# A change to a kernel

A Trainium2 kernel in raw Bass. Each change is traced through the code before it is run; then its result is given, and at the end why.

## The inputs

From the reference program:

~~~python
kernel_name = 'mk_macaron_d2_jaxref_r8_340bd6'
~~~

The reference program's inputs, by name, type and shape:

~~~text
L0_attn_x: float32 [2, 512, 256]
L0_attn_W_in: float32 [1024, 256]
L0_attn_conv_w: float32 [512, 4]
L0_attn_conv_b: float32 [512]
L0_attn_W_x: float32 [160, 512]
L0_attn_W_dt: float32 [512, 128]
L0_attn_b_dt: float32 [512]
L0_attn_A_log: float32 [512, 16]
L0_attn_Dp: float32 [512]
L0_attn_W_out: float32 [256, 512]
L0_ffn_W1: float32 [1024, 256]
L0_ffn_W2: float32 [256, 1024]
L0_ffn_W3: float32 [1024, 256]
L1_attn_Wq: float32 [256, 256]
L1_attn_bq: float32 [256]
L1_attn_Wk: float32 [256, 256]
L1_attn_bk: float32 [256]
L1_attn_Wv: float32 [256, 256]
L1_attn_bv: float32 [256]
L1_attn_Wo: float32 [256, 256]
L1_attn_bo: float32 [256]
L1_ffn_gate_w: float32 [8, 256]
L1_ffn_w1: float32 [8, 256, 176]
L1_ffn_w2: float32 [8, 176, 256]
L1_ffn_w3: float32 [8, 256, 176]
L1_ffn_sw1: float32 [256, 176]
L1_ffn_sw2: float32 [176, 256]
L1_ffn_sw3: float32 [256, 176]
~~~

## The kernel

This version passes the check below. Parts that the changes do not touch are left out, as marked.

~~~python
import concourse.bass as bass
from concourse import mybir
from contextlib import ExitStack
import numpy as np
F32 = mybir.dt.float32
BF16 = mybir.dt.bfloat16
F32R = mybir.dt.float32r
ALU = mybir.AluOpType
ACT = mybir.ActivationFunctionType
AX = mybir.AxisListType
P = 128
NB, T, D = 2, 512, 256
TC, DC = T // P, D // P
FH = 1024
FM = FH // P
DI, DS, DTR, DCONV = 512, 16, 128, 4
EC = DI // P
NE, EH = 8, 176
RC = NE * EH // P
MH = (NE + 1) * EH
# ... lines 21 to 57 left out
HEAD = 4
# ... lines 59 to 63 left out
FFN0, MAMBA, FFN1, MOE0, ATTN, MOE1 = range(6)
FFN_WORDS = 6 * DC * FH
# ... lines 66 to 101 left out
def turn(stage, b):
    return {(ATTN, 0): 8, (MOE1, 0): 9, (ATTN, 1): 10, (MOE1, 1): 11}.get((stage, b), 2 * stage + b)
# ... lines 104 to 108 left out
def build(nc, x, W_in, conv_w, conv_b, W_x, W_dt, b_dt, A_log, Dp, W_out, W1, W2, W3, Wq, bq, Wk, bk,
          Wv, bv, Wo, bo, gate_w, w1, w2, w3, sw1, sw2, sw3, const_f, const_b, aux_q, aux_k, out):
    ctx = ExitStack()
    with ctx:
# ... lines 113 to 121 left out
        xnT_hi, xnT_lo = xnT[:, 0:NB * DC * T], xnT[:, NB * DC * T:]
# ... lines 123 to 127 left out
        gateT = sb("gateT", 2 * DC * NE, F32R)
# ... lines 129 to 143 left out
        PS = ctx.enter_context(nc.psum_tensor("PS", [P, 8 * 512], F32))
# ... lines 145 to 147 left out
        def bank(i, n=1):
            return PS[:, i * 512:(i + n) * 512]
        def cut(region, at, n, dt=F32):
# ... lines 151 to 167 left out
        W1T, a = halves(a, DC * FH)
        W3T, a = halves(a, DC * FH)
# ... lines 170 to 199 left out
        w2_raw, a = cut(shared, a, DC * FH)
        w2_mix, a = cut(shared, a, DC * FH)
        w2_raw2, a = cut(shared, a, DC * FH)
# ... lines 203 to 272 left out
        xnT_high, xnT_ev = sem("xnT_high"), sem("xnT_ev")
        down_done, resid_done = sem("down_done"), sem("resid_done")
# ... lines 275 to 278 left out
        S = {}
        S[FFN0] = S[FFN1] = stage_sems(FFN0, ("up", "silu", "prod", "used"))
        for st in (MOE0, MOE1):
            S[st] = stage_sems(st, ("up", "silu", "prod", "high", "hid", "used", "score", "sig", "sigt",
                                    "comb", "combt", "combT", "cb", "mixed"))
        S[MAMBA] = stage_sems(MAMBA, ("xp", "z", "ini", "tap", "xc", "zs", "dt", "dtT", "bc", "part", "left", "dl", "abs",
                                      "e", "ln", "u", "sp", "dx", "dx_p", "B", "crows", "cst", "cld0", "cld1",
                                      "dA", "mul", "scan", "hc", "ys", "yr", "yf0", "yf"))
        F = {n: sem(f"side_{n}") for n in ("up", "lin", "hid", "used", "down", "res", "hid_late")}
        SIDE_STAGE, SIDE_BATCH = (FFN0, FFN1), (1, 0)
# ... lines 289 to 293 left out
        S[ATTN] = stage_sems(ATTN, ("qkv", "ev", "cast", "rest", "vt", "vtok", "wroteq0", "wroteq1", "wrotek0",
                                    "wrotek1", "stacked0", "stacked1", "stacked2", "stacked3", "s1", "max",
                                    "mparts", "mt", "mrows", "mstacked0", "mstacked1",
                                    "s2", "sm", "p", "v4", "av", "o4", "ot", "otok", "oT_up", "oT", "rc", "vz", "bo"))
# ... lines 298 to 312 left out
        HEADED = {"DVE": [resid_done, S[MAMBA]["mul"], S[MAMBA]["scan"], S[ATTN]["max"], S[ATTN]["otok"]]
                  + [S[st]["prod"] for st in (FFN0, MOE0, MOE1)] + [S[st]["hid"] for st in (MOE0, MOE1)],
                  "ACT": [S[ATTN]["p"], S[ATTN]["o4"]], "POOL": [S[MAMBA]["hc"]],
                  "PE": [S[MAMBA]["ys"], S[ATTN]["av"], S[ATTN]["ot"]]
                  + [S[st]["used"] for st in (FFN0, MOE0, MOE1)]}
# ... lines 318 to 327 left out
        def add_softplus(eng, b, c, step):
            pos, low = softplus_buffers(b, c)
            dt_, x_, o = delta_of[b][c], xc_of[b][c], dx[:, c * T:(c + 1) * T]
            if step == 0:
                return eng.tensor_tensor(low, low, dt_, ALU.subtract)
            if step == 1:
                return eng.tensor_tensor(low, pos, low, ALU.subtract)
            if step == 2:
                return eng.tensor_tensor(dt_, low, o, ALU.add)
            return eng.tensor_tensor(o, dt_, x_, ALU.mult)
        class TensorProgram:
            def __init__(self, pe):
                self.pe = pe
            def prepare(self):
                pe = self.pe
                pe.wait_ge(ld["const"], 16)
                for n, (name, group, dst) in enumerate(PREP_FIRST):
                    pe.wait_ge(ld[PREP_LOAD[name]], PREP_COUNT[name])
                    if n >= 4:
                        pe.wait_ge(prep_ev, n - 3)
                        pe.wait_ge(prep_low, n - 3)
                    self.transpose_group(bank(PREP_BANKS[n]), group).then_inc(prep_tr, 1)
                self.norm_transposes(1)
                pe.wait_ge(prep_ev, len(PREP_FIRST) - 2)
                pe.wait_ge(prep_low, len(PREP_FIRST) - 2)
                pe.wait_ge(ld["const_b"], 16)
            def transpose_group(self, o, group):
                for at, width, src in group:
                    last = nc.tensor.transpose(o[0:src.shape[1], at:at + width], src, ident[0:width, 0:width])
                return last
            def prepare_w2(self):
                pe = self.pe
                pe.wait_ge(w2_mixed, 6)
                pe.wait_ge(xnT_ev, 2)
                for g in range(FM // 2):
                    if g >= 2:
                        pe.wait_ge(w2_ev, g - 1)
                    for j in range(2):
                        for k in range(DC):
                            src = w2_mix[:, k * FH + (2 * g + j) * P:k * FH + (2 * g + j + 1) * P]
                            last = nc.tensor.transpose(side_bank(g)[:, (2 * j + k) * P:(2 * j + k + 1) * P], src,
                                                       ident[:, :])
                    last.then_inc(w2_up, 1)
                for g in range(FM // 2):
                    pe.wait_ge(w2_ev, g + 1 if g else 3)
                    if g == 1:
                        pe.wait_ge(w2_ev, 4)
                    if g >= 2:
                        pe.wait_ge(had_ev, g - 1)
                    nc.tensor.matmul(side_bank(g), hadamard, w2_raw2[:, g * 512:(g + 1) * 512],
                                     start=True, stop=True).then_inc(had_up, 1)
            def prepare_rest(self, m, i):
                pe = self.pe
                for n in rest_groups(m, i):
                    name, group, _ = PREP_REST[n]
                    pe.wait_ge(ld[PREP_LOAD[name]], PREP_COUNT[name])
                    if n < 2:
                        pe.wait_ge(had_ev, FM // 2)
                    else:
                        pe.wait_ge(prep_ev, len(PREP_FIRST) + n - 1)
                        pe.wait_ge(prep_low, len(PREP_FIRST) + REST_LOWS[n - 2])
                    self.transpose_group(side_bank(n), group).then_inc(prep_tr, 1)
            def product(self, o, lhs, rhs, start, stop):
                for i, (l, r) in enumerate(((1, 0), (0, 1), (0, 0))):
                    last = nc.tensor.matmul(o, lhs[l], rhs[r], start=(start and i == 0), stop=(stop and i == 2))
                return last
            def norm_transpose(self, k, ch, at=7):
                pe = self.pe
                pe.wait_ge(xn_done, k)
                if at == 7:
                    pe.wait_ge(xnT_ev, 2 * (k - 1) + ch)
                for tc in range(TC):
                    last = nc.tensor.transpose(bank(at)[:, tc * P:(tc + 1) * P],
                                               xn_tok[:, tc * D + ch * P:tc * D + (ch + 1) * P], ident[:, :])
                last.then_inc(xnT_tr, 1)
            def idle_products(self, at, count):
                for _ in range(count):
                    nc.tensor.matmul(bank(at), ident_b[:, :], zero_b[:, :], start=True, stop=True)
            def norm_transposes(self, k):
                for ch in range(DC):
                    self.norm_transpose(k, ch)
            def input_product(self, o, w, at, rows, stride, b):
                for k in range(DC):
                    cols_ = slice(k * stride + at, k * stride + at + rows)
                    x_ = bass.ds(b * DC * T + k * T, T)
# ... lines 413 to 418 stand in the diff
                for tc in range(TC):
                    o = bank(5 + tc // 2)[:, (tc % 2) * D:(tc % 2 + 1) * D]
                    for i, (rows, lhs, rhs) in enumerate(chunks):
                        last = nc.tensor.matmul(o, lhs[0:rows, tc * P:(tc + 1) * P], rhs[0:rows, :],
                                                start=(i == 0), stop=(i == len(chunks) - 1))
                last.then_inc(down_done, 1)
            def open_output(self, it):
                self.pe.wait_ge(resid_done, HEAD + it)
                for j in range(2):
                    nc.tensor.matmul(bank(5 + j), ident_b[:, :], zero_b[:, :], start=True, stop=False)
            def down_chunk(self, s, b, count, p, rows, w2, at):
                self.pe.wait_ge(s["hid"], HEAD + b * count + p + 1)
                hi, lo = ring[p % RING]
                for tc in range(TC):
                    t = slice(tc * P, (tc + 1) * P)
                    last = self.product(bank(5 + tc // 2)[:, (tc % 2) * D:(tc % 2 + 1) * D],
                                        (hi[0:rows, t], lo[0:rows, t]),
                                        (w2[0][0:rows, at:at + D], w2[1][0:rows, at:at + D]),
                                        False, p == count - 1 and tc % 2 == 1)
                last.then_inc(s["used"] if p < count - 1 else down_done, 1)
            def plain_chunk(self, s, r, m):
                self.pe.wait_ge(s["prod"], HEAD + r * FM + m + 1)
                for tc in range(TC):
                    last = nc.tensor.matmul(bank(5 + tc // 2)[:, (tc % 2) * D:(tc % 2 + 1) * D],
                                            hidden[m % RING][:, tc * P:(tc + 1) * P], W2T[:, m * D:(m + 1) * D],
                                            start=False, stop=(m == FM - 1 and tc % 2 == 1))
                last.then_inc(s["used"] if m < FM - 1 else down_done, 1)
            def side_up(self, b, i, r):
                pe, f = self.pe, F
                it = 2 * SIDE_STAGE[b] + SIDE_BATCH[b]
                h, pair = divmod(i, 4)
                m = 2 * pair + r % 2
                if r == 0:
                    pe.wait_ge(xnT_ev, 2 * it + 2)
                    pe.wait_ge(f["lin"], b * UNITS + i)
                    if b:
                        pe.wait_ge(S[MAMBA]["zs"], 6 + EC)
                w, o = ((W1T, bank(SIDE_GATE)), (W3T, bank(SIDE_LIN)))[r // 2]
                o = o[:, (r % 2) * D:(r % 2 + 1) * D]
                for k in range(DC):
                    cols_ = slice(k * FH + m * P, k * FH + (m + 1) * P)
                    at = SIDE_BATCH[b] * DC * T + k * T + h * 2 * P
                    last = self.product(o, (w[0][:, cols_], w[1][:, cols_]),
                                        (xnT_hi[:, at:at + 2 * P], xnT_lo[:, at:at + 2 * P]), k == 0, k == DC - 1)
                if r == 3:
                    last.then_inc(f["up"], 1)
            def side_down(self, b, i, r):
                pe, f = self.pe, F
                h, pair = divmod(i, 4)
                m = 2 * pair + r
                if pair == 0 and r == 0:
                    if h:
                        pe.wait_ge(f["res"], b + 1)
                    elif b:
                        pe.wait_ge(resid_done, HEAD + 2)
                    else:
                        pe.wait_ge(resid_done, HEAD + 1)
                        pe.wait_ge(S[MAMBA]["zs"], EC)
                    nc.tensor.matmul(bank(SIDE_OUT), ident_b[:, :], zero_b[:, :], start=True, stop=False)
                pe.wait_ge(*side_done(b, i, "hid"))
                for tc in range(2):
                    t = slice(r * 2 * P + tc * P, r * 2 * P + (tc + 1) * P)
                    last = nc.tensor.matmul(bank(SIDE_OUT)[:, tc * D:(tc + 1) * D], hidden[i % RING][:, t],
                                            W2T[:, m * D:(m + 1) * D], start=False,
                                            stop=(pair == 3 and r == 1 and tc == 1))
                if r == 1:
                    last.then_inc(f["used"] if pair < 3 else f["down"] if h == 0 else down_done, 1)
            def side_piece(self, b, n):
                for i in range(UNITS):
                    if up_start(i) <= n <= up_end(i):
                        return self.side_up(b, i, n - up_start(i))
                    if down_start(i) <= n <= down_end(i):
                        return self.side_down(b, i, n - down_start(i))
# ... lines 492 to 504 stand in the diff
                        if preparing:
                            self.prepare_rest(m, 1)
                    if m in (FM - 1, FM):
                        if preparing:
                            pe.wait_ge(prep_ev, len(PREP_FIRST) + len(PREP_REST))
                            pe.wait_ge(prep_low, len(PREP_FIRST) + REST_LOWS[-1])
                        self.norm_transpose(it + 2, m - (FM - 1), at=(7, 4)[m - (FM - 1)])
                    if preparing and m == 1:
                        pe.wait_ge(prep_ev, len(PREP_FIRST))
                        pe.wait_ge(prep_low, len(PREP_FIRST))
                    if m == 2:
                        self.open_output(it)
                    if m >= 2:
                        if preparing:
                            pe.wait_ge(had_ev, FM // 2)
                        self.plain_chunk(s, r, m - 2)
                    if preparing and m == 1:
                        self.prepare_w2()
                    if preparing:
                        self.prepare_rest(m, 2)
            def head_projection(self, b, i, at, evacuated):
                pe, s = self.pe, S[ATTN]
                kind, c = HEAD_PARTS[i]
                pe.wait_ge(xnT_ev, 2 * (2 * ATTN + b) + 2)
                pe.wait_ge(s["ev"], b * 6 + evacuated)
                self.input_product(bank(at), (WkT, WqT, WvT)[kind], c * P, P, D, b).then_inc(s["qkv"], 1)
            def head_values(self, b, c, at, evacuated):
                pe, s = self.pe, S[ATTN]
                pe.wait_ge(s["ev"], b * 6 + evacuated)
                pe.wait_ge(s["vtok"], b * DC + c)
                for tc in range(TC):
                    last = nc.tensor.transpose(bank(at)[:, tc * P:(tc + 1) * P], v32[c][:, tc * P:(tc + 1) * P],
                                               ident[:, :])
                last.then_inc(s["vt"], 1)
            def late_head(self, p, point):
                if p == 4:
                    self.norm_transpose(2 * ATTN + 1, point)
                if p in (5, 6, 7):
                    i = 2 * (p - 5) + point
                    self.head_projection(0, i, LATE_BANKS[i], i)
                if p == 8:
                    self.head_values(0, point, 7, 6)
            def early_head(self):
                for i in range(4):
                    self.head_projection(1, i, EARLY_BANKS[i], 0)
                for ch in range(DC):
                    self.norm_transpose(2 * MOE1 + 1, ch, at=5 + ch)
                for i in (4, 5):
                    self.head_projection(1, i, EARLY_BANKS[i], i - 3)
# ... lines 554 to 568 stand in the diff
                    nc.tensor.matmul(bank(4), expert_b[0:3 * NE, m * P:(m + 1) * P], combT[0:3 * NE, :],
                                     start=True, stop=True).then_inc(s["cb"], 1)
                for p in range(MM + 2):
                    if p < MM:
                        m = MOE_ORDER[p]
                        rows = LAST_ROWS if m == MM - 1 else P
                        if p in (0, 2, 3):
                            pe.wait_ge(s["prod"], HEAD + b * MM + max(p - 1, 0))
                        if p > 3:
                            pe.wait_ge(s["mixed"], b * RC + p - 3)
                        if early and p == 1:
                            pe.wait_ge(S[ATTN]["ev"], 6 + 6)
                        if (st, b) == (MOE0, 0):
                            pe.wait_ge(moe_up, p + 1)
                        self.input_product(bank(p % 2)[0:rows, :], w1h, m * P, rows, MH, b)
                        self.input_product(bank(2 + p % 2)[0:rows, :], w3h, m * P, rows, MH, b)\
                            .then_inc(s["up"], 1)
                    if p in (MM - 2, MM - 1) and (st, b) == (MOE0, 0):
                        self.norm_transpose(it + 2, p - (MM - 2))
                    if late:
                        self.late_head(p, 0)
                    if early and p in (0, 1):
                        self.head_values(1, p, 4, 5 + p)
                    if p == 0:
                        pe.wait_ge(s["sig"], b + 1)
                        for tc in range(TC):
                            last = nc.tensor.matmul(bank(7)[:, tc * NE:(tc + 1) * NE],
                                                    sigT[0:NE, tc * P:(tc + 1) * P], ident[0:NE, 0:NE],
                                                    start=True, stop=True)
                        last.then_inc(s["sigt"], 1)
                    if p == 2:
                        self.open_output(turn(st, b))
                    if p == 3:
                        pe.wait_ge(s["comb"], b + 1)
                        parts = route[:, COMB_AT:COMB_AT + TC * 3 * NE // 2].bitcast(BF16)
                        for tc in range(TC):
                            last = nc.tensor.transpose(bank(7)[0:3 * NE, :].bitcast(BF16)[:, tc * P:(tc + 1) * P],
                                                       parts[:, tc * 3 * NE:(tc + 1) * 3 * NE], ident_b[:, :])
                        last.then_inc(s["combt"], 1)
                        if early:
                            pe.wait_ge(S[ATTN]["vtok"], 2 * DC)
                        broadcast_weight(2, MOE_ORDER[2])
                    if 3 < p < MM:
                        broadcast_weight(p, m)
                    if p >= 2:
                        d = MOE_ORDER[p - 2]
                        if (st, b) == (MOE0, 0):
                            pe.wait_ge(moe_down, p - 1)
                        self.down_chunk(s, b, MM, p - 2, LAST_ROWS if d == MM - 1 else P, (w2_hi, w2_lo), d * D)
                    if p == 3:
                        broadcast_weight(p, m)
                    if late:
                        self.late_head(p, 1)
            def mamba_input(self, b, c):
                pe, s = self.pe, S[MAMBA]
                pe.wait_ge(xnT_ev, 2 * (2 * MAMBA + b) + 2)
                if c == EC - 1:
                    if b:
                        pe.wait_ge(s["tap"], tap_at(1, 0, 0))
                    else:
                        pe.wait_ge(resid_done, HEAD + 1)
                self.input_product(bank(XP_BANKS[b][c]), WinT, c * P, P, 2 * DI, b).then_inc(s["xp"], 1)
            def mamba_gate(self, b, c):
                self.input_product(bank(Z_BANKS[b][c]), WinT, (EC + c) * P, P, 2 * DI, b)\
                    .then_inc(S[MAMBA]["z"], 1)
            def mamba_output(self, b, c):
                pe = self.pe
                if c < 2:
                    pe.wait_ge(S[MAMBA]["yf0"], b + 1)
                else:
                    pe.wait_ge(S[MAMBA]["yf"], b * 2 + c - 1)
                for tc in range(TC):
                    last = nc.tensor.matmul(bank(MAMBA_OUT[b][tc // 2])[:, (tc % 2) * D:(tc % 2 + 1) * D],
                                            zs[:, c * T + tc * P:c * T + (tc + 1) * P],
                                            WoutT[:, c * D:(c + 1) * D], start=False,
                                            stop=(c == EC - 1 and tc % 2 == 1))
                if c == EC - 1:
                    last.then_inc(down_done, 1)
            def open_state_output(self, b):
                for j in range(2):
# ... lines 649 to 781 left out
            def attention(self, b):
                pe, s, it = self.pe, S[ATTN], 2 * ATTN + b
                def scores_by_query(first, end, quad, before):
                    with pe.Fori(first, end) as g:
                        for qc in range(TC):
                            n = (qc + 1) * P
                            pe.wait_ge(s["max"], HEAD + b * 32 + g * 4 + qc - 3)
                            if qc == 2 and first == 0:
                                pe.wait_ge(resid_done, HEAD + turn(ATTN, b))
# ... lines 791 to 794 left out
                            for j in range(2):
                                o = bank(2 * qc + j)
                                nc.tensor.matmul(o[:, 0:n], q_stack[0:MAX_ROW, bass.ds((g * 2 + j) * T + qc * P, P)],
                                                 k_stack[0:MAX_ROW, bass.ds((g * 2 + j) * T, n)],
# ... lines 799 to 929 left out
        class ScalarProgram:
# ... lines 931 to 963 left out
            def norm_evacuate(self, k, target, chunks=range(DC), banks=(7, 7)):
                for ch in chunks:
                    self.act.wait_ge(xnT_tr, 2 * (k - 1) + ch + 1)
                    nc.scalar.activation(xnT_hi[:, bass.ds(target * DC * T + ch * T, T)], bank(banks[ch]), ACT.Copy)\
                        .then_inc(xnT_high, 1)
# ... lines 969 to 981 left out
            def norm_scale(self, k):
# ... lines 983 to 985 left out
                for tc in range(TC):
                    x_ = xn_tok[:, tc * D:(tc + 1) * D]
                    last = nc.scalar.activation(x_, x_, ACT.Copy, scale=stats[:, 40 + tc:41 + tc])
# ... lines 989 to 1015 left out
            def ffn(self, st, b):
                act, s, it = self.act, S[st], 2 * st + b
                r, preparing = int(st == FFN1), st == FFN0
                nc.scalar.preload_act_table(ACT.Silu)
                if st == FFN1:
# ... lines 1021 to 1040 left out
            def head_evacuate(self, b, i, at):
# ... lines 1042 to 1044 left out
                cs = slice(c * T, (c + 1) * T)
# ... lines 1046 to 1082 left out
            def early_head(self):
# ... lines 1084 to 1086 left out
                self.norm_sd(2 * MOE1 + 1, loaded=True)
                for i in (2, 3):
                    self.head_evacuate(1, i, EARLY_BANKS[i])
                self.norm_evacuate(2 * MOE1 + 1, 0, banks=(5, 6))
                for i in (4, 5):
                    self.head_evacuate(1, i, EARLY_BANKS[i])
            def moe(self, st, b):
                act, s, it = self.act, S[st], 2 * st + b
                late, early = (st, b) == (MOE0, 1), (st, b) == (MOE1, 0)
# ... lines 1096 to 1099 left out
                if (st, b) == (MOE1, 1):
# ... lines 1101 to 1103 left out
                act.wait_ge(s["score"], b + 1)
                nc.scalar.activation(sigT[0:NE, :], bank(7)[0:NE, :], ACT.Exp, scale=-1.0).then_inc(s["sig"], 1)
# ... lines 1106 to 1113 left out
                for p in range(2, MM + 1):
                    if p == MM // 2 and (st, b) == (MOE0, 0):
# ... lines 1116 to 1122 left out
                    if p == 3:
                        act.wait_ge(s["combt"], b + 1)
                        nc.scalar.activation(combT[0:3 * NE, :], bank(7)[0:3 * NE, :].bitcast(BF16)[:, 0:T],
                                             ACT.Copy).then_inc(s["combT"], 1)
                    self.high(s, b, MM, p - 1, rows(p - 1))
                    if p in (MM - 2, MM - 1) and (st, b) == (MOE0, 0):
# ... lines 1129 to 1141 left out
            def mamba_silu(self, b, c):
                act, s = self.act, S[MAMBA]
                act.wait_ge(s["tap"], tap_at(b, c, 0))
                x_ = xc_of[b][c]
                nc.scalar.activation(x_, x_, ACT.Silu).then_inc(s["xc"], 1)
# ... lines 1147 to 1318 left out
        class VectorProgram:
# ... lines 1320 to 1369 left out
            def rows_of_x(self, b):
                return [x_tok[:, bass.ds((b * TC + tc) * D, D)] for tc in range(TC)]
# ... lines 1372 to 1403 left out
            def norm_low(self, k, target, chunks=range(DC), banks=(7, 7)):
                for ch in chunks:
                    self.dve.wait_ge(xnT_high, 2 * (k - 1) + ch + 1)
                    x_ = bass.ds(target * DC * T + ch * T, T)
                    nc.vector.tensor_tensor(xnT_lo[:, x_], bank(banks[ch]), xnT_hi[:, x_], ALU.subtract)\
                        .then_inc(xnT_ev, 1)
            def residual(self, it, b, scale, banks=(5, 6)):
                dve = self.dve
                dve.wait_ge(down_done, it + 1)
                for h in range(2):
                    r = x_tok[:, bass.ds((b * TC + 2 * h) * D, 2 * D)]
                    last = nc.vector.scalar_tensor_tensor(r, bank(banks[h]), scale, r, ALU.mult, ALU.add)
                last.then_inc(resid_done, 1)
                dve.wait_ge(resid_done, HEAD + it + 1)
# ... lines 1418 to 1438 left out
            def side_residual(self, b, h):
# ... lines 1440 to 1444 left out
                nc.vector.scalar_tensor_tensor(r, bank(SIDE_OUT), 0.5, r, ALU.mult, ALU.add)\
                    .then_inc(f["res"] if h == 0 else resid_done, 1)
                if h:
                    dve.wait_ge(resid_done, HEAD + it + 1)
            def ffn(self, st, b):
                s, it = S[st], 2 * st + b
                r, preparing = int(st == FFN1), st == FFN0
                if st == FFN1:
                    self.norm_low(it + 1, 1, banks=(4, 5))
                for p in range(FM + 1):
# ... lines 1455 to 1462 left out
                    if st == FFN1 and p == 0:
# ... lines 1464 to 1484 left out
            def moe(self, st, b):
                dve, s, it = self.dve, S[st], 2 * st + b
                late, early = (st, b) == (MOE0, 1), (st, b) == (MOE1, 0)
# ... lines 1488 to 1492 left out
                if (st, b) == (MOE1, 1):
# ... lines 1494 to 1500 left out
                for p in range(2, MM + 1):
                    if p == MM // 2 and (st, b) == (MOE0, 0):
# ... lines 1503 to 1513 left out
                    if p in (MM - 2, MM - 1) and (st, b) == (MOE0, 0):
# ... lines 1515 to 1519 left out
                self.residual(turn(st, b), b, 0.5)
            def route_weights(self, s, b, between):
                dve, v = self.dve, nc.vector
                n = TC * NE
                score, weight = route[:, 0:n], route[:, n:2 * n]
                rank, rest = route[:, 2 * n:3 * n], route[:, 3 * n:4 * n]
                total = route[:, 4 * n:4 * n + TC]
                above = route[:, 256:256 + n * NE]
                equal = route[:, 512:512 + n * NE]
                def grid(t):
                    return t.rearrange("p (t e f) -> p t e f", t=TC, e=NE)
                s3 = score.rearrange("p (t e) -> p t e", t=TC)
                other = s3.unsqueeze(2).broadcast_to([P, TC, NE, NE])
                own = s3.unsqueeze(3).broadcast_to([P, TC, NE, NE])
                dve.wait_ge(s["sigt"], b + 1)
                self.link(v.tensor_scalar_add(score, bank(7)[:, 0:n], 1.0))
                self.link(v.reciprocal(score, score))
# ... lines 1537 to 1539 left out
                self.link(v.tensor_tensor(eq, eq, lower.unsqueeze(1).broadcast_to([P, TC, NE * NE]), ALU.mult))
                self.link(v.tensor_tensor(above, above, equal, ALU.add))
                self.link(v.reduce_sum(rank, above.rearrange("p (a f) -> p a f", f=NE), AX.X))
                between()
                self.link(v.scalar_tensor_tensor(weight, rank, 1.5, score, ALU.is_lt, ALU.mult))
# ... lines 1545 to 1549 left out
                self.link(v.tensor_tensor(w3d, w3d, total.unsqueeze(2).broadcast_to([P, TC, NE]), ALU.mult))
# ... lines 1551 to 1571 left out
            def mamba(self, b):
# ... lines 1573 to 1579 left out
                def add_skip(half, of=b):
                    dve.wait_ge(s["ys"], HEAD + of * STEPS + (half + 1) * DS)
                    for j in range(2):
                        x_ = xc_of[of][2 * half + j]
                        v.scalar_tensor_tensor(x_, x_, c_D[:, 2 * half + j:2 * half + j + 1],
# ... lines 1585 to 1650 left out
                if b == 1:
                    self.side_prod(1, UNITS - 1)
                    add_skip(1)
                    for j in range(2):
                        c = slice((2 + j) * T, (3 + j) * T)
# ... lines 1656 to 1661 left out
            def attention(self, b):
                dve, v, s, it = self.dve, nc.vector, S[ATTN], 2 * ATTN + b
                v4 = v_four.rearrange("p (k j e) -> p k j e", k=TC, j=4)
                def maxima(half):
                    with dve.Fori(half * HH // 2, (half + 1) * HH // 2) as g:
                        for n, qc in enumerate(((0, 1, 2, 3), (0, 2, 1, 3))[half]):
# ... lines 1668 to 1670 left out
                            v.reduce_max(m_all.rearrange("p (h c) -> p h c", c=TC)[:, bass.ds(g * 2, 2), qc],
# ... lines 1672 to 1681 left out
                def load_values(hq):
                    dve.wait_ge(s["vtok"], b * DC + DC)
                    dve.wait_ge(s["av"], HEAD + b * NH + hq * 4)
                    v.tensor_copy(v4[:, :, :, 0:HD],
                                  v_tok.rearrange("p (k f) -> p k f", k=TC)[:, :, bass.ds(hq * 4 * HD, 4 * HD)]
                                  .rearrange("p k (j e) -> p k j e", j=4)).then_inc(s["v4"], 1)
                def divide(hq):
# ... lines 1689 to 1692 left out
                    v.tensor_tensor(o_tok.rearrange("p (t f) -> p t f", t=TC)[:, :, bass.ds(hq * 4 * HD, 4 * HD)]
# ... lines 1694 to 1736 left out
        for name, rows, width, dst in (("W1", FH, D, W1T), ("W3", FH, D, W3T), ("Win", 2 * DI, D, WinT),
# ... lines 1738 to 1746 left out
        PREP.append(("gate", [[(k * NE, NE, raw["gate"][0:NE, k * P:(k + 1) * P]) for k in range(DC)]]))
        PREP_DST["gate"] = [(P, gateT[:, 0:DC * NE], DC * NE, gateT[:, DC * NE:])]
# ... lines 1749 to 1773 left out
        def _(sp):
# ... lines 1775 to 1810 left out
            for dst, w, sw in ((w1s, w1, sw1), (w3s, w3, sw3)):
                for k in range(DC):
                    v = dst[:, k * MH:(k + 1) * MH]
                    sp.dma_start(v[:, 0:NE * EH].rearrange("p (e h) -> p e h", e=NE),
                                 w[:, k * P:(k + 1) * P, :].rearrange("e p h -> p e h")).then_inc(ld["moe"], 16)
                sp.dma_start(dst[:, :].rearrange("p (k h) -> p k h", k=DC)[:, :, NE * EH:MH],
# ... lines 1817 to 1824 left out
            def attention_moves(b):
                s = S[ATTN]
                sources = (("k", k_parts, scratch_k, k_stack), ("q", q_parts, scratch_q, q_stack))
                for c in range(DC):
# ... lines 1829 to 1835 left out
                    for quad in range(2):
                        heads = slice((2 * c + quad) * 4 * T, (2 * c + quad + 1) * 4 * T)
                        own = slice(quad * 4, (quad + 1) * 4)
# ... lines 1839 to 1858 left out
            for b in range(NB):
                sp.wait_ge(resid_done, HEAD + turn(MOE1, b) + 1)
# ... lines 1861 to 1865 left out
        def _(pool):
# ... lines 1867 to 1870 left out
            def mamba(b):
# ... lines 1872 to 1876 left out
                else:
                    for j in range(2):
                        c = slice((2 + j) * T, (3 + j) * T)
# ... lines 1880 to 1893 left out
                for t in range(STEPS):
# ... lines 1895 to 1908 left out
                    if t in (DS + 3, DS + 5):
                        j = (t - DS - 3) // 2
                        c = slice(j * T, (j + 1) * T)
# ... lines 1912 to 1936 left out
            def halve_down(p):
                m = MOE_ORDER[p]
                rows = slice(0, rows_of_chunk(m))
# ... lines 1940 to 1949 left out
            pool.wait_ge(down_done, 2 * FFN1 + 2)
# ... lines 1951 to 1954 left out
            for b in range(NB):
# ... lines 1956 to 1962 left out
                x_ = x_tok[:, b * TC * D:(b + 1) * TC * D].rearrange("p (t d) -> p t d", t=TC)
                nc.gpsimd.tensor_tensor(x_, x_, bo_all[:, :].unsqueeze(1).broadcast_to([P, TC, D]), ALU.add)\
                    .then_inc(s["bo"], 1)
        @block.scalar
        def _(act):
            act.dma_start(raw["gate"][0:NE, :], gate_w).then_inc(ld["gate"], 16)
# ... lines 1969 to 1984 left out
            prog.ffn(FFN1, 1)
            prog.moe(MOE0, 0)
            prog.moe(MOE0, 1)
            for b in range(NB):
                prog.attention(b)
                prog.moe(MOE1, b)
        @block.vector
        def _(dve):
# ... lines 1993 to 1998 left out
            prog.once(lambda: prog.ffn(FFN1, 1))
            prog.once(lambda: prog.moe(MOE0, 0))
            prog.once(lambda: prog.moe(MOE0, 1))
            for b in range(NB):
                prog.once(lambda: prog.attention(b))
                prog.once(lambda: prog.moe(MOE1, b))
        @block.tensor
        def _(pe):
# ... lines 2007 to 2012 left out
            prog.ffn(FFN1, 1)
            prog.moe(MOE0, 0)
            prog.moe(MOE0, 1)
            for b in range(NB):
                prog.attention(b)
                prog.moe(MOE1, b)
# ... lines 2019 to 2023 left out
def _constants():
# ... lines 2025 to 2039 left out
    e = np.arange(NE)
# ... lines 2041 to 2047 left out
    for r in range(RC * P):
        for part in range(3):
            c[part * NE + r // EH, CB["expert"][0] + r] = 1
# ... lines 2051 to 2081 left out
~~~

## The check

Each version is built for the chip and then run in the instruction-level simulator with its race detector on. The run must end, and the outputs must be finite and agree with the reference within bounds. A version can fail by a data race, a semaphore race, a deadlock, NaN or inf, wrong values, a read of memory that it has not written, or a refusal by the build. The simulator fills memory that was never written with NaN and refuses most reads of bytes that still belong to an earlier tile. The race detector takes semaphore waits and drains, with what follows from them, as order. Queue order serves between TensorE's matmuls and transposes, except in the row-tile case below; on another engine it does not order a compute instruction's write after an earlier compute instruction's read, whatever the distance. It also counts as data races, when nothing orders them, two engines on one PSUM bank and 32-partition quadrant, reads included; two matmuls from different row tiles of one tiling mode into one bank and quadrant; and two Pool instructions in which different Q7 cores both read or both write the same 16 partitions, the cores being counted from each operand's start partition. A wait on an engine's compute instruction covers its earlier compute instructions. Most reads of SBUF or PSUM bytes last written under another tensor's name are refused, padding included.

## Change 1, to the kernel above

~~~diff
--- before.py
+++ after.py
@@ -413,6 +413,17 @@
                     last = self.product(o, (w[0][:, cols_], w[1][:, cols_]), (xnT_hi[:, x_], xnT_lo[:, x_]),
                                         k == 0, k == DC - 1)
                 return last
+            def first_product(self, o, w, at, rows, stride, b, k_norm):
+                pe = self.pe
+                for k in range(DC):
+                    cols_ = slice(k * stride + at, k * stride + at + rows)
+                    x_ = bass.ds(b * DC * T + k * T, T)
+                    pe.wait_ge(xnT_high, 2 * (k_norm - 1) + k + 1)
+                    nc.tensor.matmul(o, w[1][:, cols_], xnT_hi[:, x_], start=(k == 0), stop=False)
+                    nc.tensor.matmul(o, w[0][:, cols_], xnT_hi[:, x_], start=False, stop=False)
+                    pe.wait_ge(xnT_ev, 2 * (k_norm - 1) + k + 1)
+                    last = nc.tensor.matmul(o, w[0][:, cols_], xnT_lo[:, x_], start=False, stop=(k == DC - 1))
+                return last
             def down(self, it, chunks):
                 pe = self.pe
                 pe.wait_ge(resid_done, HEAD + it)
@@ -492,13 +503,13 @@
             def ffn(self, st, b):
                 pe, s, it = self.pe, S[st], 2 * st + b
                 r, preparing = int(st == FFN1), st == FFN0
-                pe.wait_ge(xnT_ev, 2 * it + 2)
                 for m in range(FM + 2):
-                    if st == FFN1 and m == 1:
-                        pe.wait_ge(resid_done, HEAD + it)
                     if m < FM:
                         pe.wait_ge(s["prod"], HEAD + r * FM + max(m - 1, 0))
-                        self.input_product(bank(m % 2), W1T, m * P, P, FH, b)
+                        if m == 0:
+                            self.first_product(bank(0), W1T, 0, P, FH, b, it + 1)
+                        else:
+                            self.input_product(bank(m % 2), W1T, m * P, P, FH, b)
                         if preparing:
                             self.prepare_rest(m, 0)
                         self.input_product(bank(2 + m % 2), W3T, m * P, P, FH, b).then_inc(s["up"], 1)
@@ -554,15 +565,19 @@
             def moe(self, st, b):
                 pe, s, it = self.pe, S[st], 2 * st + b
                 late, early = (st, b) == (MOE0, 1), (st, b) == (MOE1, 0)
+                gate_w = (gateT[:, 0:DC * NE], gateT[:, DC * NE:])
                 if early:
                     self.early_head()
                     pe.wait_ge(S[ATTN]["ev"], 6 + 4)
                 if (st, b) == (MOE1, 1):
                     for ch in range(DC):
                         self.norm_transpose(it + 1, ch, at=5 + ch)
-                pe.wait_ge(xnT_ev, 2 * it + 2)
-                self.input_product(bank(7)[0:NE, :], (gateT[:, 0:DC * NE], gateT[:, DC * NE:]), 0, NE, NE, b)\
-                    .then_inc(s["score"], 1)
+                if (st, b) == (MOE1, 1):
+                    score = self.first_product(bank(7)[0:NE, :], gate_w, 0, NE, NE, b, it + 1)
+                else:
+                    pe.wait_ge(xnT_ev, 2 * it + 2)
+                    score = self.input_product(bank(7)[0:NE, :], gate_w, 0, NE, NE, b)
+                score.then_inc(s["score"], 1)
                 def broadcast_weight(p, m):
                     pe.wait_ge(s["combT"], b + 1)
                     pe.wait_ge(s["prod"], HEAD + b * MM + p)
~~~

### Trace

**Step 1. The diff in order.**
- New `first_product`: same three hi/lo products as `input_product`, with waits on `xnT_high` and `xnT_ev` per chunk k. It reads `xnT_hi`, `xnT_lo` and both weight halves, and writes `o`.
- `ffn`: the opening `pe.wait_ge(xnT_ev, 2 * it + 2)` goes. The FFN1 wait `resid_done, HEAD + it` at m == 1 goes. The m == 0 W1 product into bank 0 becomes `first_product`.
- `moe`: `gate_w` names the gate halves. Only (MOE1, 1) takes `first_product` into `bank(7)[0:NE, :]`; the others keep the old wait and product. `score.then_inc` serves both arms.

**Step 2. Are the semaphore values in `first_product` right?**
`norm_evacuate` on ScalarE waits `xnT_tr, 2 * (k - 1) + ch + 1`, writes `xnT_hi` and increments `xnT_high` once. `norm_low` waits the same number on `xnT_high`, writes `xnT_lo` and increments `xnT_ev` once. Chunk ch of norm k is therefore count 2(k-1)+ch+1 on both.
- FFN0, b=0: it = 0, k_norm = 1. Waits are high 1, ev 1, high 2, ev 2. The old wait was ev 2.
- FFN1, b=1: it = 5, k_norm = 6. Waits are high 11, ev 11, high 12, ev 12. The old wait was ev 12.
- MOE1, b=1: it = 11, k_norm = 12. Waits are 23, 23, 24, 24. The old wait was ev 24.

Each semaphore has one incrementing engine in the printed code, so no other increment can meet the wait early. The final ev value equals the removed one, so everything after the first product keeps that order.

**Step 3. Data and accumulation.**
With k = 0: `w[1]` × hi with start, `w[0]` × hi, then `w[0]` × lo after ev. With k = 1: the same, with stop on the last. These are the same three terms in another order. Only the first matmul has start; the Trainium skill's PSUM page says the first of a group clears the bits and later ones add. One group, one bank, K of 128, output M of 128 or 8: nothing else opens a group in bank 0 or 7 between. Every hi read follows its `xnT_high` count and every lo read its `xnT_ev` count. `norm_low(it + 1, 1, ...)` targets slot 1 and the product reads `b * DC * T` with b = 1, so the columns match. Values hold.

**Step 4. Can the new waits hang?**
`norm_evacuate` needs `xnT_tr`, raised by PE transposes. For MOE1, b=1 those are issued just above, into banks 5 and 6. For FFN0 they come in `prepare`. For FFN1 they had to precede the old ev 12 wait as well, and no transpose was moved. The removed waits only loosen PE. `first_product` holds PE for ev 12, as before, so there is no new cycle.

**Step 5. Bank 7 in MOE1, b=1: is an earlier reader still active at the first matmul?**
That matmul now follows `xnT_high` 23, not ev 24. Attention used all eight banks (`bank(2 * qc + j)`), read by VectorE and ScalarE. Before this product, PE runs `norm_transpose`, which waits `xn_done, 12`. `norm_scale` on VectorE produces that norm from `stats`, which depend on x after the attention residual on VectorE. So VectorE reads before that residual are ordered through the norm chain, and ScalarE's earlier reads by its own `xnT_high`. During the product VectorE reads `bank(5)` and `bank(6)` in `norm_low`, not 7. The statistics lines are left out, but the dependency through x stands.

**Step 6. Bank 0 in FFN0.**
`prepare` ends with `prep_ev` and `prep_low` at `len(PREP_FIRST) - 2`, leaving two groups possibly unread. Could one be in bank 0? `PREP_BANKS` is left out. The m = 1 products write banks 1 and 3 before the wait for the full `len(PREP_FIRST)`, which suggests that the last two groups sit outside the up-projection banks. The weights at m = 0 were transposed and their counts waited. `W3T` into bank 2 still follows ev 2. No printed line contradicts this.

**Step 7. Bank 0 in FFN1.**
The first matmul follows `xnT_high` 11. Norm 6 comes after the mamba residual of batch 1, so mamba readers on VectorE before it are ordered through `xn_done`. A VectorE read of bank 0 between its `xn_done` increment and `norm_low` would escape; the only candidates are side-work reads, taken next.

**Step 8. The removed `resid_done` wait, HEAD + 5.**
That count includes residual 4, `side_residual(1, 1)`, which reads `bank(SIDE_OUT)`. VectorE has an FFN1 block at p == 0 after `norm_low`, left out; it could hold that residual, so ev 12 need not cover it. Without the wait, m = 1 writes banks 1 and 3 with only `prod` HEAD + 8, already met. Is SIDE_OUT 1 or 3?

Its constant is left out, but uses narrow it. `side_down` for b = 0 waits `resid_done, HEAD + 1` before opening SIDE_OUT; residual 0 reads banks `(5, 6)` by default. That points to 5 or 6. `side_up` for b = 0 waits `xnT_ev, 2 * it + 2` with it = 1, and norm 2 was transposed into `(7, 4)`. FFN1's norm 6 goes through banks 4 and 5, so with the side residual pending SIDE_OUT fits 6.

Bank 6 is next written by `open_output(it)` at m == 2, which still waits `resid_done, HEAD + it` = HEAD + 5, before any matmul into 5 or 6. `plain_chunk` follows it. The m = 2 up products go to banks 0 and 2, before that wait but again not SIDE_OUT.

**Step 9. Gate and linear side banks against m = 1.**
Their readers finish before `hid` of the last unit, and PE's `side_down` waits `side_done(b, i, "hid")` before its down matmuls, which are earlier on PE's own stream. Even if they were banks 1 or 3, that would order them.

The `hidden` ring is written by VectorE, and the PE reads of the last side units are earlier than `down_done`; VectorE's waits on them are untouched.

**Step 10. Weighing.**
Counts, accumulation, operands and progress hold. The riskiest change is the dropped FFN1 wait: a PSUM race would follow if SIDE_OUT were bank 1 or 3. The printed waits place it in 5 or 6, where `self.pe.wait_ge(resid_done, HEAD + it)` in `open_output` closes it. The riskiest new access is the early write to bank 7, closed by `pe.wait_ge(xn_done, k)`. The forecast is a pass, with a data race as the remaining risk.

Verdict before the run: it passes the check (chance of passing: 70 in 100).

### Result

The version passed the check. It also gave the right result on a Trainium2 chip.

## Why change 1 passed

A near version failed with a data race:

~~~text
PsumBankConflict: PSUM bank conflict (core 0): PE WRITE(PS) and the earlier DVE READ(PS) both use PSUM bank 7, partitions 0-31, and nothing orders them: the earlier instruction is DVE instruction #494 and engine PE is only synchronized with DVE instructions through #493.
Prior Instruction I-3355 : DVE TensorTensor wait:S[xnT_high]>=13 out=[dt.float32r@xnT_set+2048:[[4096, 128], [1, 512]]] in=[dt.float32@PS_set+3584:[[4096, 128], [1, 512]], dt.float32r@xnT_set:[[4096, 128], [1, 512]]] op=AluOpType.subtract  update:S[xnT_ev]++1
[cut]
~~~

From that version to this one:

~~~diff
--- before.py
+++ after.py
@@ -566,4 +566,5 @@
                 pe, s, it = self.pe, S[st], 2 * st + b
                 late, early = (st, b) == (MOE0, 1), (st, b) == (MOE1, 0)
+                gate_w = (gateT[:, 0:DC * NE], gateT[:, DC * NE:])
                 if early:
                     self.early_head()
@@ -572,6 +573,10 @@
                     for ch in range(DC):
                         self.norm_transpose(it + 1, ch, at=5 + ch)
-                self.first_product(bank(7)[0:NE, :], (gateT[:, 0:DC * NE], gateT[:, DC * NE:]), 0, NE, NE, b, it + 1)\
-                    .then_inc(s["score"], 1)
+                if (st, b) == (MOE1, 1):
+                    score = self.first_product(bank(7)[0:NE, :], gate_w, 0, NE, NE, b, it + 1)
+                else:
+                    pe.wait_ge(xnT_ev, 2 * it + 2)
+                    score = self.input_product(bank(7)[0:NE, :], gate_w, 0, NE, NE, b)
+                score.then_inc(s["score"], 1)
                 def broadcast_weight(p, m):
                     pe.wait_ge(s["combT"], b + 1)
~~~

The riskiest place is the router score product, which PE writes to `bank(7)[0:NE, :]`. Releasing it on `xnT_high` is safe only if VectorE is not still subtracting from bank 7.

The near version did that in every `moe` call. Its message names a VectorE subtract with `wait:S[xnT_high]>=13`, reading `PS_set+3584`, which is 7 × 512, so bank 7. Count 13 is norm 7, chunk 0: MOE0, b=0, with it = 6. FFN1, b=1 (it = 5) transposes that norm with `at=(7, 4)[m - (FM - 1)]`, so chunk 0 lies in bank 7. `first_product` also waits only for `xnT_high` 13, so nothing orders PE's matmul after that read.

Here that call keeps `pe.wait_ge(xnT_ev, 2 * it + 2)`, ev 14, which follows the subtracts. Of the `moe` calls only (MOE1, 1) starts early, and there `self.norm_transpose(it + 1, ch, at=5 + ch)` puts both chunks in banks 5 and 6. VectorE's matching `norm_low` call is left out.

The rule that two engines may not share a PSUM bank and quadrant unordered is in the message and in the Trainium skill's PSUM page, which treats a collision as a hardware error.

The trace in hindsight. Step 5 decided it: during the product `norm_low` uses banks 5 and 6, not 7. For bank 7, Step 10 credits only `pe.wait_ge(xn_done, k)`, which orders older reads; `at=5 + ch` removes the concurrent one. The trace never asked why the other `moe` calls keep ev 2 * it + 2, so the near hazard (norm 7 through `(7, 4)`) went unnamed. Steps 6 to 9 lean on left-out lines: `PREP_BANKS`, SIDE_OUT, VectorE's FFN1 block and the side readers. The pass settles in the simulator that dropping the `resid_done` wait leaves no race the detector sees; the actual SIDE_OUT bank stays unprinted.

To carry over. When a matmul is released on the first evacuation (`xnT_high`) instead of the second (`xnT_ev`), check for each call which PSUM bank the second reader still reads and whether the product writes that bank.
